# A change to a kernel

A Trainium2 kernel in raw Bass. Each change is traced through the code before it is run; then its result is given, and at the end why.

## The inputs

The reference program's inputs, by name, type and shape:

~~~text
x: float32 [6250, 256]
src: int32 [200000]
dst: int32 [200000]
L0_gnn_W_P_w: float32 [256, 128]
L0_gnn_W_P_b: float32 [128]
L0_gnn_W_pos: float32 [1, 128]
L0_gnn_q1: float32 [128, 128]
L0_gnn_k1: float32 [128, 128]
L0_gnn_v1: float32 [128, 128]
L0_gnn_ln1_s: float32 [128]
L0_gnn_ln1_b: float32 [128]
L0_gnn_q2: float32 [128, 128]
L0_gnn_k2: float32 [128, 128]
L0_gnn_v2: float32 [128, 128]
L0_gnn_ln2_s: float32 [128]
L0_gnn_ln2_b: float32 [128]
L0_gnn_inv_w: float32 [128, 256]
L0_gnn_inv_b: float32 [256]
L0_mix_w_norm1: float32 [256]
L0_mix_w_qkv: float32 [256, 768]
L0_mix_w_out: float32 [256, 256]
L0_mix_b_out: float32 [256]
L0_mix_w_norm2: float32 [256]
L0_ffn_W_gat: float32 [256, 16]
L0_ffn_att_src: float32 [4, 4]
L0_ffn_att_dst: float32 [4, 4]
L0_ffn_b_gat: float32 [16]
L0_ffn_ln_gamma: float32 [16]
L0_ffn_ln_beta: float32 [16]
L0_ffn_W1: float32 [4, 256, 512]
L0_ffn_b1: float32 [4, 512]
L0_ffn_W2: float32 [4, 512, 256]
L0_ffn_b2: float32 [4, 256]
L0_ffn_edge_index: int32 [2, 131072]
~~~

## The kernel

This version passes the check below. Parts that the changes do not touch are left out, as marked.

~~~python
from contextlib import ExitStack, contextmanager
import numpy as np
import concourse.bass as bass
from concourse import mybir
ALU = mybir.AluOpType
ACT = mybir.ActivationFunctionType
AX = mybir.AxisListType.X
AXY = mybir.AxisListType.XY
F32 = mybir.dt.float32
BF16 = mybir.dt.bfloat16
F16 = mybir.dt.float16
I32 = mybir.dt.int32
LANES = 128
PAIR = 2
NODE_TILE = 125
WIDTH = 20
BLOCK = 2 * WIDTH
BUCKETS = 50
RUN = 16
SPANS = 3
SLOTS_F = SPANS * RUN
OWN = 8192
GROUP = 4
SLOTS = 4
# ... lines 25 to 40 left out
class Graph:
    def __init__(self, nc, name, key, other, edges, parts, nodes):
# ... lines 43 to 54 left out
        self.edge_tiles = PAIR * self.pairs
        self.chunks = -(-(self.edge_tiles + SLOTS_F) // LANES)
        self.table = nc.dram_tensor(f"{name}_table", [LANES * LANES * self.chunks], F32, kind="Internal").ap()
# ... lines 58 to 66 left out
def sem_set(nc, ctx, prefix, names):
    handles = ctx.enter_context(semaphores(nc, [f"{prefix}_{n}" for n in names]))
    return dict(zip(names, handles))
def constants(nc, ctx):
    def sb(name, shape, dt=F32):
        return ctx.enter_context(nc.sbuf_tensor(name, shape, dt))
# ... lines 73 to 76 left out
    c.ident16 = sb("ident16", [LANES, LANES], BF16)
# ... lines 78 to 110 left out
def sort_constants(nc, st, pairs):
    def sb(name, shape, dt=F32):
        return st.enter_context(nc.sbuf_tensor(f"sort_{name}", shape, dt))
# ... lines 114 to 124 left out
    s.prev, s.same, s.before = (sb(n, [LANES, GROUPS]) for n in ("prev", "same", "before"))
    with semaphores(nc, ["sort_const_steps"]) as (ready,), nc.Block() as block:
        @block.gpsimd
        def _(pool):
# ... lines 129 to 150 left out
            def keep(mask, rule, pattern, base, by):
                chain(pool.affine_select(out=mask[:], in_=mask[:], compare_op=rule, fill=0.0, base=base,
                                         pattern=pattern, channel_multiplier=by))
# ... lines 154 to 161 left out
def sort_edges(nc, c, s, g):
    p, n, blocks = g.parts, g.groups, g.blocks
    rows = SPANS * LANES
    with ExitStack() as st:
        def sb(name, shape, dt=F32):
            return st.enter_context(nc.sbuf_tensor(f"{g.name}_{name}", shape, dt))
# ... lines 168 to 198 left out
        ps_a, ps_b, ps_c = psum("ps_a", 2), psum("ps_b", 2), psum("ps_c", 1)
# ... lines 200 to 235 left out
        def _(dve):
# ... lines 237 to 308 left out
            for k in range(blocks):
                last = dve.tensor_scalar(past[:, k, :], s.row_no[0:BUCKETS + 1], row0_t[:, 2 * k:2 * k + 1], None,
# ... lines 311 to 366 left out
        def _(act):
            for k in range(blocks):
# ... lines 369 to 372 left out
                act.copy(slot[:, k % 2], slot_i[:, k % 2]).then_inc(m["slot16"], 1)
        @block.tensor
        def _(pe):
# ... lines 376 to 392 left out
            pe.transpose(ps_b[0:BUCKETS, 3 * n:4 * n], tile0[:, 1:], c.ident[0:n, 0:n]).then_inc(m["turned"], 1)
# ... lines 394 to 399 left out
            for a in range(2):
                half = g.pairs // 2
# ... lines 402 to 444 left out
def unpack(nc, st, c, g):
    g.idx = st.enter_context(nc.sbuf_tensor(f"{g.name}_idx", [LANES, g.edge_tiles], I32))
    g.loc = st.enter_context(nc.sbuf_tensor(f"{g.name}_loc", [LANES, g.edge_tiles], BF16))
    per = 4
    rounds = -(-g.edge_tiles // (per * LANES))
    with ExitStack() as us:
# ... lines 451 to 456 left out
        m = sem_set(nc, us, f"{g.name}_un", ["lists_in", "turned", "steps", "taken", "row_ready", "rows_out"])
        block = us.enter_context(nc.Block())
        @block.sync
        def _(sp):
            sp.dma_start(lists[:], g.table.rearrange("(q p l) -> p q l", p=LANES, l=LANES)).then_inc(m["lists_in"], 16)
# ... lines 462 to 475 left out
        def _(dve):
# ... lines 477 to 481 left out
            for r in range(rounds):
# ... lines 483 to 489 left out
                last = dve.tensor_scalar(g.loc[:, a:b], near_r, 1.0, None, ALU.subtract)
# ... lines 491 to 497 left out
def wait(eng, sem, value):
    if not isinstance(value, int) or value > 0:
        eng.wait_ge(sem, value)
# ... lines 501 to 517 left out
def edge_steps(eng, total, parts, beside=None, last=0):
    lags = [lag for lag, _ in parts]
    for n in range(-max(lags), max(total - min(lags), last)):
        for lag, part in parts:
            k = n + lag
            if 0 <= k < total:
                part(k, k // SLOTS, k % SLOTS)
        if beside is not None:
            beside(n)
def node_steps(eng, total, parts):
    pipeline(eng, total, 2, parts)
def load_local(sp, g, local, sems, used, beside=None, last=0):
    def part(k, r, j):
        wait(sp, used, (k - SLOTS) + 1)
        sp.nop(nofuse=True)
# ... lines 533 to 537 left out
def gather_rows(pool, g, rows, source, gathered, used, also=None):
    for k in range(g.edge_tiles // GROUP):
        j = k % SLOTS
        for read in (used, also):
            if read is not None:
                wait(pool, read, (k - SLOTS) + 1)
        for e in range(GROUP):
            t = k * GROUP + e
            pool.indirect_dma_start(rows(j, e), None, source,
                                    bass.IndirectOffsetOnAxis(ap=g.idx[:, t:t + 1], axis=0))\
                .then_inc(gathered[j], 16)
# ... lines 549 to 551 left out
def attend(nc, c, name, g, qs, kv, acc, mix=None):
    with ExitStack() as st:
        def sb(n, shape, dt=F32):
            return st.enter_context(nc.sbuf_tensor(f"{name}_{n}", shape, dt))
# ... lines 556 to 567 left out
        m = sem_set(nc, st, name, ["tiles_in", "one_hots", "near_hots", "q_ready", "prods",
                                   "dots", "clips", "exps", "weighted", "summed", "added"])
        m["gathered"] = c.gathered[name]
        m["local_in"] = st.enter_context(semaphores(nc, [f"{name}_local_in{j}" for j in range(SLOTS)]))
        total = g.edge_tiles // GROUP
        side = Mix(nc, c, st=st, **mix) if mix else None
        last = side.last if side else 0
# ... lines 575 to 578 left out
        def _(sp):
            sp.dma_start(tile_of[:], g.pair_tile.rearrange("(a n) -> a n", a=1)).then_inc(m["tiles_in"], 16)
# ... lines 581 to 587 left out
        def _(pe):
            pe.wait_ge(m["tiles_in"], 16)
# ... lines 590 to 598 left out
            def add_up(k, r, j):
                pe.wait_ge(m["weighted"], k + 1)
                pe.wait_ge(m["one_hots"], k + 1)
                wait(pe, m["added"], 2 * (k - 2) + 2)
# ... lines 603 to 619 left out
        def _(dve):
            dve.wait_ge(m["tiles_in"], 16)
            def dots(k, r, j):
                dve.wait_ge(m["q_ready"], k + 1)
                dve.wait_ge(m["gathered"][j], (r + 1) * (16 * GROUP))
# ... lines 625 to 628 left out
            def one_hot(k, r, j):
                wait(dve, m["summed"], (k - SLOTS) + 1)
# ... lines 631 to 638 left out
            def sum_dots(k, r, j):
                dve.wait_ge(m["prods"], k + 1)
                wait(dve, m["clips"], k - 1)
                dve.tensor_reduce(dots_sb[:, j % 2, :], prod[:].rearrange("p (h d) -> p h d", d=HEAD),
                                  AX, ALU.add).then_inc(m["dots"], 1)
# ... lines 644 to 654 left out
            def add_sums(k, r, j):
                dve.wait_ge(m["summed"], k + 1)
                for p in range(GROUP // PAIR):
                    t = node_tile(dve, k * (GROUP // PAIR) + p)
                    a = at(acc, t)
                    wait(dve, m["added"], 2 * k + p)
                    dve.tensor_tensor(a, a, ps_sum[j % 2][0:NODE_TILE, p * 256:p * 256 + SUMS], ALU.add)\
                        .then_inc(m["added"], 1)
            edge_steps(dve, total, [(0, dots), (2, near_hot), (0, sum_dots), (-1, weigh), (0, clip), (1, one_hot),
                                    (-2, add_sums)], side and (lambda n: side.vector(dve, n)), last)
GIN = 256
# ... lines 666 to 673 left out
MIX_PACE, MIX_BATCH, MIX_RING = 8, 5, 7
class Mix:
    def __init__(self, nc, c, ins, st, X, mean, rstd, mean_rstd, mix_rstd, key_values, key_sums):
        def sb(n, shape, dt=F32):
            return st.enter_context(nc.sbuf_tensor(f"mix_{n}", shape, dt))
        def psum(n):
            return st.enter_context(nc.psum_tensor(f"mix_{n}", [LANES, 512], F32))
        self.c, self.ins, self.X, self.tiles, self.two = c, ins, X, X.shape[1], KC * NODE_TILE
# ... lines 682 to 692 left out
        self.ps_t, self.ps_q, self.ps_o, self.ps_h = (psum(n) for n in ("ps_t", "ps_q", "ps_o", "ps_h"))
        self.m = sem_set(nc, st, "mix", ["w_in", "w_ready", "normed", "turned", "turned_sb", "q_ps", "q_copied",
# ... lines 695 to 697 left out
        self.last = MIX_PACE * (self.tiles - 1) + 21 + MIX_BATCH
    def tile_at(self, n, offset):
        t, late = divmod(n - offset, MIX_PACE)
# ... lines 701 to 705 left out
        m, ins = self.m, self.ins
# ... lines 707 to 713 left out
    def vector(self, dve, n):
# ... lines 715 to 736 left out
        if t is not None:
            dve.wait_ge(m["o_ps"], t + 1)
            wait(dve, m["o_ready"], t)
            dve.tensor_scalar(self.den[:], self.ps_o[:, two:2 * two], 1e-6, None, ALU.add).then_inc(m["den"], 1)
# ... lines 741 to 745 left out
        if t is not None:
            dve.wait_ge(m["inverse"], t + 1)
            wait(dve, m["h_ps"], t)
            dve.tensor_tensor(self.o[:], self.ps_o[:, 0:two], self.den[:], ALU.mult).then_inc(m["o_ready"], 1)
        t = self.tile_at(n, 15)
        if t is not None:
# ... lines 752 to 754 left out
            dve.tensor_tensor(h, h, self.ps_h[0:NODE_TILE, 0:GIN], ALU.add).then_inc(m["h_out"], 1)
# ... lines 756 to 763 left out
        if t is not None:
            dve.wait_ge(m["squared"], t + 1)
            dve.tensor_reduce(at2(self.ms, t), self.square[:], AX, ALU.add).then_inc(m["ms"], 1)
# ... lines 767 to 826 left out
    def scalar(self, act, n):
        m = self.m
        t = self.tile_at(n, 4)
        if t is not None:
            act.wait_ge(m["turned"], t + 1)
            wait(act, m["q_ps"], t)
            act.copy(self.xT[:], self.ps_t[:, 0:self.two].rearrange("p (c n) -> p c n", c=KC))\
                .then_inc(m["turned_sb"], 1)
        t = self.tile_at(n, 6)
        if t is not None:
            act.wait_ge(m["q_ps"], t + 1)
            wait(act, m["q_ready"], t)
            act.copy(self.q_raw[:], self.ps_q[:, 0:self.two]).then_inc(m["q_copied"], 1)
        t = self.tile_at(n, 8)
        if t is not None:
            act.wait_ge(m["q_min"], t + 1)
            act.activation(self.q[:], self.q[:], ACT.Exp).then_inc(m["q_exped"], 1)
        t = self.tile_at(n, 14)
        if t is not None:
            wait(act, m["scaled"], t + 1 - MIX_RING)
            act.nop(nofuse=True)
            wait(act, m["stepped"], t + 1 - MIX_RING)
            act.nop(nofuse=True)
            act.activation(self.H[:, t % MIX_RING], self.X[:, t], ACT.Identity, scale=at2(self.rstd, t),
                           bias=at2(self.mean_rstd, t)).then_inc(m["h_base"], 1)
        b = self.batch_at(n, 18)
        if b is not None:
            a = b * MIX_BATCH
            act.wait_ge(m["ms"], a + MIX_BATCH)
            act.activation(self.ms[:, a:a + MIX_BATCH], self.ms[:, a:a + MIX_BATCH], ACT.Sqrt, scale=1.0 / GIN,
                           bias=self.c.eps6[0:NODE_TILE, :]).then_inc(m["root"], 1)
FH, EXPERTS = 4, 4
FE = FH * EXPERTS
SPLIT = 3
ROW = FE + FH + SPLIT * FH // 2
# ... lines 862 to 867 left out
def enter(nc, c, ins, X, E, qs, kv, acc, mean, rstd, mean_rstd, mix_rstd, key_values, key_sums):
# ... lines 869 to 872 left out
    with ExitStack() as st:
        def sb(n, shape, dt=F32):
            return st.enter_context(nc.sbuf_tensor(f"enter_{n}", shape, dt))
# ... lines 876 to 895 left out
        m = sem_set(nc, st, "enter", ["w_in", "w_ready", "cleared", "chain", "var_ready", "std_ready", "ms_ready",
# ... lines 897 to 912 left out
        def _(sp):
# ... lines 914 to 916 left out
            rows = kv.rearrange("(t p) d -> t p d", p=NODE_TILE)
            for t in range(tiles):
                sp.wait_ge(m["kv_copied"], t + 1)
                sp.nop(nofuse=True)
                sp.dma_start(rows[t], kv_sb[:, t % 2, :]).then_inc(stored[t % 2], 16)
# ... lines 922 to 928 left out
        def _(dve):
            chain = Chain(dve, m["chain"])
            dve.memset(v[:, :, :, LANES:LANES + 1], 1.0).then_inc(m["w_ready"], 1)
            def statistics(t):
                if t % CHUNK == 0:
                    dve.wait_ge(x_in[t // CHUNK], 16)
                last = dve.bn_stats(stats[:, t], X[:, t])
# ... lines 936 to 1053 left out
        def _(act):
# ... lines 1055 to 1068 left out
            def copy_turned(t, h):
                act.wait_ge(m["turned"], t + 1)
                wait(act, m["projected"], t - 1)
                act.copy(xT[:, h], turned_ps.rearrange("p (c n) -> p c n", c=KC)).then_inc(m["turned_sb"], 1)
            def copy_mix_kv(t, h):
# ... lines 1074 to 1078 left out
                act.activation(v[:, h, :, 0:LANES],
                               ps_kv[h][0:NODE_TILE, GIN:2 * GIN].rearrange("p (c n) -> p c n", c=KC), ACT.Identity,
                               scale=at2(ratio, t)).then_inc(m["v_copied"], 1)
            def copy_kv(t, h):
                act.wait_ge(m["qkv"], t + 1)
                act.copy(qs[:, t], ps_p[0:NODE_TILE, 0:D]).then_inc(m["q_copied"], 1)
                wait(act, stored[h], t // 2 * 16)
                act.nop(nofuse=True)
                act.copy(kv_sb[:, h, :], ps_p[0:NODE_TILE, D:3 * D]).then_inc(m["kv_copied"], 1)
# ... lines 1088 to 1110 left out
class Norm:
    def __init__(self, nc, c, name, st, acc, E, scale, shift):
        def sb(n, shape):
            return st.enter_context(nc.sbuf_tensor(f"{name}_{n}", shape, F32))
        self.c, self.acc, self.E, self.scale, self.shift = c, acc, E, scale, shift
# ... lines 1116 to 1118 left out
        self.m = sem_set(nc, st, name, ["w_in", "var_ready", "root_ready", "normed"])
# ... lines 1120 to 1122 left out
    def vector(self, dve, chain, i):
# ... lines 1124 to 1136 left out
        dve.tensor_reduce(var, self.tmp[:], AX, ALU.add).then_inc(m["var_ready"], 1)
# ... lines 1138 to 1144 left out
    def scalar(self, act, i):
        m, a = self.m, slice(i * CHUNK, (i + 1) * CHUNK)
        act.wait_ge(m["var_ready"], i + 1)
        act.activation(self.var[:, a], self.var[:, a], ACT.Sqrt, scale=1.0 / D, bias=self.c.eps6[0:NODE_TILE, :])\
            .then_inc(m["root_ready"], 1)
def between(nc, c, ins, acc, E, qs, kv):
    tiles = E.shape[1]
    chunks = tiles // CHUNK
    with ExitStack() as st:
        def sb(n, shape, dt=F32):
            return st.enter_context(nc.sbuf_tensor(f"between_{n}", shape, dt))
# ... lines 1156 to 1162 left out
        m = sem_set(nc, st, "between", ["w_in", "chain", "cleared", "turned", "turned_sb", "qkv", "q_copied",
# ... lines 1164 to 1167 left out
        def _(sp):
# ... lines 1169 to 1171 left out
            rows = kv.rearrange("(t p) d -> t p d", p=NODE_TILE)
            for t in range(tiles):
                sp.wait_ge(m["kv_copied"], t + 1)
                sp.nop(nofuse=True)
                sp.dma_start(rows[t], kv_sb[:, t % 2, :]).then_inc(stored[t % 2], 16)
# ... lines 1177 to 1208 left out
        def _(act):
            def copy_turned(t, h):
                act.wait_ge(m["turned"], t + 1)
                wait(act, m["qkv"], t - 1)
                act.copy(ET[:, h, :], ps_t[h][:, 0:NODE_TILE]).then_inc(m["turned_sb"], 1)
            def copy_qkv(t, h):
                act.wait_ge(m["qkv"], t + 1)
                act.copy(qs[:, t], ps_p[h][0:NODE_TILE, 0:D]).then_inc(m["q_copied"], 1)
                wait(act, stored[h], t // 2 * 16)
                act.nop(nofuse=True)
                act.copy(kv_sb[:, h, :], ps_p[h][0:NODE_TILE, D:3 * D]).then_inc(m["kv_copied"], 1)
# ... lines 1220 to 1229 left out
def leave(nc, c, ins, acc, E, X, mean, rstd, row, a_dst, best, table, x_rows, x_turned, layer):
    tiles = E.shape[1]
    chunks = tiles // CHUNK
    with ExitStack() as st:
        def sb(n, shape, dt=F32):
            return st.enter_context(nc.sbuf_tensor(f"leave_{n}", shape, dt))
# ... lines 1236 to 1249 left out
        m = sem_set(nc, st, "leave", ["w_in", "chain", "turned", "turned_sb", "x_ps", "added", "var_ready",
# ... lines 1251 to 1255 left out
        def _(sp):
# ... lines 1257 to 1271 left out
            sp.wait_ge(m["rows"], 1)
            sp.dma_start(table.rearrange(TILE_ROWS, p=NODE_TILE), row[:]).then_inc(m["stored"], 16)
# ... lines 1274 to 1278 left out
        def _(pe):
# ... lines 1280 to 1285 left out
            def times_inv(t, h):
                pe.wait_ge(m["turned_sb"], t + 1)
                wait(pe, m["added"], t - 1)
# ... lines 1289 to 1317 left out
        def _(act):
            def copy_turned(t, h):
                act.wait_ge(m["turned"], t + 1)
                wait(act, m["x_ps"], t - 1)
                act.copy(ET[:, h, :], ps_t[h][:, 0:NODE_TILE]).then_inc(m["turned_sb"], 1)
# ... lines 1323 to 1333 left out
            def h_out(t, h):
                act.wait_ge(m["h_ps"], t + 1)
                act.copy(row[:, t, 0:FE], ps_h[h][0:NODE_TILE, 0:FE]).then_inc(m["h_out"], 1)
# ... lines 1337 to 1354 left out
        def _(dve):
            chain = Chain(dve, m["chain"])
            normal.vector(dve, chain, 0)
            for i in range(chunks):
                a = slice(i * CHUNK, (i + 1) * CHUNK)
                for t in range(i * CHUNK, (i + 1) * CHUNK + 1):
                    if t < (i + 1) * CHUNK:
                        dve.wait_ge(m["x_ps"], t + 1)
                        dve.tensor_tensor(X[:, t], X[:, t], ps_x[t % 2][0:NODE_TILE, 0:GIN], ALU.add)\
                            .then_inc(m["added"], 1)
                    if t > i * CHUNK:
                        dve.wait_ge(m["added"], t)
                        last = dve.bn_stats(stats[:, t - 1], X[:, t - 1])
                chain(last)
# ... lines 1369 to 1373 left out
                chain(dve.tensor_scalar(var[:, a], var[:, a], 1.0 / GIN, None, ALU.mult))
# ... lines 1375 to 1379 left out
                                         op0=ALU.mult, op1=ALU.mult).then_inc(m["stats"], 1)
                if i + 1 < chunks:
                    normal.vector(dve, chain, i + 1)
            dve.wait_ge(m["h_out"], tiles)
            dve.wait_ge(m["w_in"], 80)
            for n, sums in ((0, row[:, :, FE:FE + FH]), (1, a_dst[:])):
                chain(dve.tensor_tensor(tmp[:], row[:, :, 0:FE], over(att[:, n, :], tiles), ALU.mult))
                chain(dve.tensor_reduce(sums, tmp[:].rearrange("p t (h e) -> p t h e", e=EXPERTS), AX, ALU.add))
# ... lines 1388 to 1393 stand in the diff
            return st.enter_context(nc.sbuf_tensor(f"max_{n}", shape, dt))
# ... lines 1395 to 1410 stand in the diff
        topped = [m["topped0"], m["topped1"], m["topped2"], m["topped3"]]
        m["gathered"] = c.gathered["max"]
        m["local_in"] = st.enter_context(semaphores(nc, [f"max_local_in{j}" for j in range(SLOTS)]))
        total = g.edge_tiles // GROUP
        layer.buffers(st)
        block = st.enter_context(nc.Block())
        @block.sync
        def _(sp):
            sp.dma_start(tile_of[:], g.pair_tile.rearrange("(a n) -> a n", a=1)).then_inc(m["tiles_in"], 16)
            layer.load_x(sp, 0)
            load_local(sp, g, local, m, m["far_ready"], lambda n: layer.sync(sp, n), layer.last)
# ... lines 1422 to 1446 stand in the diff
        def _(act):
            def copy_a(k, r, j):
# ... lines 1449 to 1480 stand in the diff
                    t = dve.value_load(tile_of[0:1, bass.ds(k * (GROUP // PAIR) + p, 1)], min_val=0,
                                       max_val=g.tiles - 1)
                    wait(dve, m["maxed"], 2 * k + p)
                    dve.tensor_tensor(at(best, t), at(best, t), top[:, j % 2, p, :], ALU.max).then_inc(m["maxed"], 1)
            edge_steps(dve, total, [(1, far_of), (0, tops), (-1, maxes)], lambda n: layer.vector(dve, n), layer.last)
def router_weights(nc, c, row, a_dst, best, node_info, gacc):
    tiles = row.shape[1]
    with ExitStack() as st:
        def sb(n, shape):
            return st.enter_context(nc.sbuf_tensor(f"self_{n}", shape, F32))
        info = sb("info", [NODE_TILE, tiles, 2 * FH])
        rest = sb("rest", [NODE_TILE, tiles, 2 * FH])
        own = sb("own", [NODE_TILE, tiles, FH])
        m = sem_set(nc, st, "self", ["chain", "own_ready", "exp_ready"])
        block = st.enter_context(nc.Block())
        @block.vector
        def _(dve):
            chain = Chain(dve, m["chain"])
            top = info[:, :, FH:2 * FH]
            chain(dve.tensor_tensor(top, best[:], a_dst[:], ALU.add))
            chain(dve.scalar_tensor_tensor(out=top, in0=top, scalar=0.2, in1=top, op0=ALU.mult, op1=ALU.max))
            chain(dve.tensor_tensor(own[:], row[:, :, FE:FE + FH], a_dst[:], ALU.add))
            chain(dve.scalar_tensor_tensor(out=own[:], in0=own[:], scalar=0.2, in1=own[:], op0=ALU.mult, op1=ALU.max))
            dve.tensor_tensor(own[:], own[:], top, ALU.subtract).then_inc(m["own_ready"], 1)
# ... lines 1505 to 1507 left out
            for h in range(FH):
                last = dve.tensor_tensor(gacc[:, :, h * EXPERTS:(h + 1) * EXPERTS],
                                         row[:, :, h * EXPERTS:(h + 1) * EXPERTS],
                                         gacc[:, :, FE + h:FE + h + 1].broadcast_to([NODE_TILE, tiles, EXPERTS]), ALU.mult)
            chain(last)
        @block.scalar
        def _(act):
            act.wait_ge(m["own_ready"], 1)
            act.activation(gacc[:, :, FE:FE + FH], own[:], ACT.Exp).then_inc(m["exp_ready"], 1)
WIDE = 8
SPLIT_SUMS = SPLIT * (FE + FH)
def neighbour_sum(nc, c, g, src_sb, node_info, gacc, ans):
    pairs = WIDE // PAIR
    with ExitStack() as st:
        def sb(n, shape, dt=F32):
            return st.enter_context(nc.sbuf_tensor(f"gs_{n}", shape, dt))
# ... lines 1524 to 1537 left out
        m = sem_set(nc, st, "gs", ["tiles_in", "cleared", "one_hots", "near_hots", "fetched", "info", "sums", "leaky",
# ... lines 1539 to 1541 left out
        total = g.edge_tiles // WIDE
        block = st.enter_context(nc.Block())
        def steps(eng, pieces):
# ... lines 1545 to 1548 left out
        def _(sp):
            sp.dma_start(tile_of[:], g.pair_tile.rearrange("(a n) -> a n", a=1)).then_inc(m["tiles_in"], 16)
# ... lines 1551 to 1561 left out
        def _(pool):
            def weigh(k, r, j):
                pool.wait_ge(m["exps"], k + 1)
                pool.tensor_tensor(vals[:, j % 2, :, 0:FE].rearrange("p e (h x) -> p e h x", h=FH),
                                  src_of(k)[:, :, 0:FE].rearrange("p e (h x) -> p e h x", h=FH),
                                  vals[:, j % 2, :, FE:FE + FH].unsqueeze(3)
                                  .broadcast_to([LANES, WIDE, FH, EXPERTS]), ALU.mult).then_inc(m["weighted"], 1)
# ... lines 1569 to 1578 left out
        def _(pe):
            pe.wait_ge(m["tiles_in"], 16)
# ... lines 1581 to 1594 left out
            def add_up(k, r, j):
                pe.wait_ge(m["split"], k + 1)
                pe.wait_ge(m["one_hots"], k + 1)
                wait(pe, m["added"], pairs * (k - 2) + pairs)
# ... lines 1599 to 1607 left out
        def _(act):
            def exps(k, r, j):
                act.wait_ge(m["less"], k + 1)
                wait(act, m["split"], k - 1)
                act.activation(vals[:, j % 2, :, FE:FE + FH], e_sb[:, j % 2], ACT.Exp).then_inc(m["exps"], 1)
            def high(k, r, j):
                act.wait_ge(m["weighted"], k + 1)
                wait(act, m["summed"], k - 1)
                act.copy(parts[:, j % 2, :, 0, :], vals[:, j % 2]).then_inc(m["high"], 1)
            def middle(k, r, j):
                act.wait_ge(m["rest"], k + 1)
                act.copy(parts[:, j % 2, :, 1, :], rest[:, j % 2]).then_inc(m["middle"], 1)
            steps(act, [(-1, middle), (0, exps), (0, high)])
        @block.vector
        def _(dve):
# ... lines 1623 to 1625 left out
            dve.wait_ge(m["tiles_in"], 16)
            def gather_info(k, r, j):
                dve.wait_ge(m["fetched"], k + 1)
                wait(dve, m["less"], k - 1)
                dve.tensor_reduce(info[:, j % 2], ps_n[j % 2][:, 0:WIDE * SPLIT * 2 * FH]
                                  .rearrange("p (e n f) -> p e f n", e=WIDE, n=SPLIT), AX, ALU.add).then_inc(m["info"], 1)
# ... lines 1632 to 1636 left out
            def one_hot(k, r, j):
                wait(dve, m["summed"], (k - 4) + 1)
                dve.tensor_tensor(hot[:, j], node_no[:], g.loc[:, bass.ds(k * WIDE, WIDE)].unsqueeze(2)
                                  .broadcast_to([LANES, WIDE, NODE_TILE]), ALU.is_equal).then_inc(m["one_hots"], 1)
# ... lines 1641 to 1653 left out
            def add_sum(p):
                def add(k, r, j):
                    t = node_tile(dve, k * pairs + p)
                    dve.wait_ge(m["summed"], k + 1)
                    wait(dve, m["added"], pairs * k + p)
                    dve.tensor_tensor(at(acc3, t), at(acc3, t), ps_sum[j % 2][0:NODE_TILE, p * SPLIT_SUMS:
                                                                              (p + 1) * SPLIT_SUMS], ALU.add)\
                        .then_inc(m["added"], 1)
# ... lines 1662 to 1664 left out
            dve.wait_ge(m["added"], pairs * total)
            for n in range(SPLIT):
                chain(dve.tensor_tensor(gacc[:], gacc[:], acc3[:, :, n * (FE + FH):(n + 1) * (FE + FH)], ALU.add))
def gates(nc, c, ins, gacc, gate, ans):
    tiles = gacc.shape[1]
    with ExitStack() as st:
        def sb(n, shape):
            return st.enter_context(nc.sbuf_tensor(f"gate_{n}", shape, F32))
# ... lines 1673 to 1679 left out
        m = sem_set(nc, st, "gate", ["w_in", "chain", "var_ready", "root_ready", "exp_in", "exp_ready"])
# ... lines 1681 to 1695 left out
        def _(dve):
# ... lines 1697 to 1700 left out
            for h in range(FH):
                last = dve.tensor_tensor(agg[:, :, h * EXPERTS:(h + 1) * EXPERTS],
# ... lines 1703 to 1711 left out
            dve.tensor_reduce(var[:], sq[:], AX, ALU.add).then_inc(m["var_ready"], 1)
# ... lines 1713 to 1730 left out
            dve.tensor_tensor(score[:], score[:], each(mean[:], EXPERTS), ALU.subtract).then_inc(m["exp_in"], 1)
# ... lines 1732 to 1735 left out
            chain(dve.tensor_tensor(gate[:], score[:], each(mean[:], EXPERTS), ALU.mult))
# ... lines 1737 to 1739 left out
PARTS = 2 * EXPERTS
FIRST = 8
class Experts:
    def __init__(self, nc, c, ins, tiles, x_turned, outs, st):
        def sb(n, shape):
            return st.enter_context(nc.sbuf_tensor(f"ex_{n}", shape, F32, side="right"))
        self.nc, self.c, self.ins, self.x_turned, self.outs = nc, c, ins, x_turned, outs
        self.steps = tiles // 2
        self.units = self.steps * PARTS
        self.w1 = sb("w1", [LANES, EXPERTS, KC, HIDDEN])
        self.w2 = sb("w2", [LANES, EXPERTS, HC, GIN])
        self.b1 = sb("b1", [LANES, EXPERTS, HC])
        self.b2 = sb("b2", [NODE_TILE, EXPERTS, GIN])
        self.m = sem_set(nc, st, "ex", ["w_in", "hidden", "gelus", "summed", "added"])
        self.loads = 16 * (2 + 2 * EXPERTS)
        self.last = FIRST + (self.units + 16) * 4 // 3 + 2
    def load_weights(self, sp):
        m, ins = self.m, self.ins
        sp.dma_start(self.w1[:], ins["L0_ffn_W1"].rearrange("e (c p) n -> p e c n", p=LANES)).then_inc(m["w_in"], 16)
        sp.dma_start(self.w2[:], ins["L0_ffn_W2"].rearrange("e (c p) n -> p e c n", p=LANES)).then_inc(m["w_in"], 16)
        for e in range(EXPERTS):
            sp.dma_start(self.b1[:, e, :], ins["L0_ffn_b1"][e].rearrange("(c p) -> p c", p=LANES),
                         allow_slow_non_contiguous=True).then_inc(m["w_in"], 16)
            load_row(sp, self.b2[:, e, :], ins["L0_ffn_b2"][e], m["w_in"])
    def buffers(self, st):
        def sb(n, shape):
# ... lines 1766 to 1772 stand in the diff
        self.saved = st.enter_context(semaphores(self.nc, [f"ex_saved{j}" for j in range(2)]))
    def unit(self, n):
        u = (n - FIRST) * 3 // 4
        return u if n == FIRST or n > FIRST and u != (n - 1 - FIRST) * 3 // 4 else None
    def load_x(self, sp, s):
        wait(sp, self.m["hidden"], PARTS * (s - 1))
        sp.dma_start(self.xT[:, s % 2].rearrange("p t c n -> p t (c n)"),
                     self.x_turned[2 * s:2 * s + 2].rearrange("t p f -> p t f")).then_inc(self.x_in[s % 2], 16)
    def sync(self, sp, n):
        u = self.unit(n)
        if u is None:
            return
# ... lines 1785 to 1798 stand in the diff
            return
        if u == 0:
            pe.wait_ge(m["w_in"], self.loads)
        v = u - 3
        if 0 <= v < self.units:
            e, k = v % PARTS // 2, v % 2
            pe.wait_ge(m["gelus"], v // 2 * 2 + 2)
            wait(pe, m["added"], v)
            for hc in range(HC):
                ins = pe.matmul(self.ps_o[0:NODE_TILE, 0:GIN], self.hid[:, e % 2, hc, k * NODE_TILE:(k + 1) * NODE_TILE],
                                self.w2[:, e, hc, :], start=hc == 0, stop=hc == HC - 1)
            ins.then_inc(m["summed"], 1)
        if u < self.units:
            s, e, k = u // PARTS, u % PARTS // 2, u % 2
            if u % PARTS == 0:
# ... lines 1814 to 1822 left out
    def scalar(self, act, n):
        m, u = self.m, self.unit(n)
        if u is None or u >= self.units:
            return
        if u == 0:
            act.wait_ge(m["w_in"], self.loads)
        e, k = u % PARTS // 2, u % 2
        act.wait_ge(m["hidden"], u + 1)
        wait(act, m["summed"], u // 2 * 2 - 2)
        for i in range(2):
            ins = act.activation(self.hid[:, e % 2, 2 * k + i, :], self.ps_h[:, i * TWO:(i + 1) * TWO], ACT.Gelu,
                                 bias=self.b1[:, e, 2 * k + i:2 * k + i + 1])
        ins.then_inc(m["gelus"], 1)
    def vector(self, dve, n):
        m, u = self.m, self.unit(n)
        if u is None or not 0 <= u - 3 < self.units:
            return
        v = u - 3
# ... lines 1841 to 1852 stand in the diff
        self.nc, self.x_rows, self.outs, self.pairs = nc, x_rows, outs, tiles // 2
        self.early = st.enter_context(nc.sbuf_tensor("ans_early", [NODE_TILE, EARLY, 2, ALL], F32, side="right"))
        self.loaded = st.enter_context(semaphores(nc, [f"ans_loaded{j}" for j in range(HELD)]))
    def more(self, st):
        self.late = st.enter_context(self.nc.sbuf_tensor("ans_late", [NODE_TILE, HELD - EARLY, 2, ALL], F32))
    def slot(self, p):
        j = p % HELD
        return self.early[:, j] if j < EARLY else self.late[:, j - EARLY]
    def load(self, q, p):
        to, done = self.slot(p), self.loaded[p % HELD]
        q.dma_start(to[:, :, 0:EXPERTS * GIN], self.outs[2 * p:2 * p + 2].rearrange("t p f -> p t f")).then_inc(done, 16)
        q.dma_start(to[:, :, EXPERTS * GIN:ALL], self.x_rows.rearrange(TILE_ROWS, p=NODE_TILE)[:, 2 * p:2 * p + 2])\
            .then_inc(done, 16)
def answer(nc, ans, gate, out):
    with ExitStack() as st:
        stored = st.enter_context(semaphores(nc, [f"ans_stored{j}" for j in range(HELD)]))
        m = sem_set(nc, st, "ans", ["added"])
# ... lines 1870 to 1872 left out
        def _(sp):
            for p in range(HELD, pairs):
                sp.wait_ge(stored[p % HELD], 16)
                ans.load(sp, p)
        @block.scalar
        def _(act):
            for p in range(pairs):
                act.wait_ge(m["added"], PARTS * (p + 1))
                act.dma_start(out.rearrange(TILE_ROWS, p=NODE_TILE)[:, 2 * p:2 * p + 2],
                              ans.slot(p)[:, :, EXPERTS * GIN:ALL]).then_inc(stored[p % HELD], 16)
            for j in range(HELD):
                act.wait_ge(stored[j], 16 * len(range(j, pairs, HELD)))
        @block.vector
        def _(dve):
            for p in range(pairs):
                dve.wait_ge(ans.loaded[p % HELD], 32 * (p // HELD + 1))
                for e in range(EXPERTS):
                    for n in range(2):
                        x = ans.slot(p)[:, n, EXPERTS * GIN:ALL]
                        if e:
                            dve.wait_ge(m["added"], PARTS * p + 2 * e + n - 1)
                        dve.scalar_tensor_tensor(out=x, in0=ans.slot(p)[:, n, e * GIN:(e + 1) * GIN],
                                                 scalar=at(gate, 2 * p + n)[:, e:e + 1], in1=x, op0=ALU.mult,
                                                 op1=ALU.add).then_inc(m["added"], 1)
# ... lines 1897 to 1903 stand in the diff
        gnn = Graph(nc, "gnn", ins["src"], ins["dst"], 200000, NODE_TILE, 6250)
        ei = ins["L0_ffn_edge_index"]
        gat = Graph(nc, "gat", ei[1], ei[0], 131072, NODE_TILE, 6250)
        tiles = gnn.tiles
        kv = nc.dram_tensor("kv", [gnn.nodes, 2 * D], F32, kind="Internal").ap()
        x_rows = nc.dram_tensor("x_rows", [gnn.nodes, GIN], F32, kind="Internal").ap()
        x_turned = nc.dram_tensor("x_turned", [tiles, LANES, KC * NODE_TILE], F32, kind="Internal").ap()
        outs = nc.dram_tensor("outs", [tiles, NODE_TILE, EXPERTS * GIN], F32, kind="Internal").ap()
        rows = nc.dram_tensor("rows", [gnn.nodes, ROW], F32, kind="Internal").ap()
        place(nc, c, (gnn, gat))
        def sb(stack, name, shape, dt=F32):
            return stack.enter_context(nc.sbuf_tensor(name, shape, dt))
        mean, rstd = (sb(ctx, n, [NODE_TILE, tiles]) for n in ("mean", "rstd"))
        routed = ctx.enter_context(ExitStack())
        weights, x_stack = ExitStack(), ExitStack()
        X = sb(x_stack, "X", [NODE_TILE, tiles, GIN])
        with ExitStack() as gs:
# ... lines 1921 to 1933 left out
                attend(nc, c, "att2", gnn, qs, kv, acc)
            row, a_dst, best = (routed.enter_context(nc.sbuf_tensor(n, [NODE_TILE, tiles, width], F32, side="right"))
                                for n, width in (("row", ROW), ("a_dst", FH), ("best", FH)))
            layer = Experts(nc, c, ins, tiles, x_turned, outs, weights)
            leave(nc, c, ins, acc, E, X, mean, rstd, row, a_dst, best, rows, x_rows, x_turned, layer)
        x_stack.close()
        gate = sb(ctx, "gate", [NODE_TILE, tiles, EXPERTS])
        with ExitStack() as gs:
# ... lines 1942 to 1948 stand in the diff
                router_weights(nc, c, row, a_dst, best, node_info, gacc)
                ans = Answer(nc, ctx, x_rows, outs, tiles)
                neighbour_sum(nc, c, gat, src_sb, node_info, gacc, ans)
            ans.more(gs)
            gates(nc, c, ins, gacc, gate, ans)
            answer(nc, ans, gate, out)
def kernel(**inputs):
    import concourse.bacc as bacc
    from concourse.bass_utils import run_bass_kernel_spmd as run
    nc = bacc.Bacc("TRN2", target_bir_lowering=False, num_devices=1)
    arrays, ins = {}, {}
# ... lines 1960 to 1962 left out
        ins[name] = nc.dram_tensor(f"in_{name}", a.shape, mybir.dt.from_np(a.dtype), kind="ExternalInput").ap()
# ... lines 1964 to 1967 left out
~~~

## The check

Each version is built for the chip and then run in the instruction-level simulator with its race detector on. The run must end, and the outputs must be finite and agree with the reference within bounds. A version can fail by a data race, a semaphore race, a deadlock, NaN or inf, wrong values, a read of memory that it has not written, or a refusal by the build. The simulator fills memory that was never written with NaN and refuses most reads of bytes that still belong to an earlier tile. The race detector takes semaphore waits and drains, with what follows from them, as order. Queue order serves between TensorE's matmuls and transposes, except in the row-tile case below; on another engine it does not order a compute instruction's write after an earlier compute instruction's read, whatever the distance. It also counts as data races, when nothing orders them, two engines on one PSUM bank and 32-partition quadrant, reads included; two matmuls from different row tiles of one tiling mode into one bank and quadrant; and two Pool instructions in which different Q7 cores both read or both write the same 16 partitions, the cores being counted from each operand's start partition. A wait on an engine's compute instruction covers its earlier compute instructions. Most reads of SBUF or PSUM bytes last written under another tensor's name are refused, padding included.

## Change 1, to the kernel above

~~~diff
--- before.py
+++ after.py
@@ -1388,6 +1388,7 @@
             parts = row[:, :, FE + FH:ROW].bitcast(BF16)
             split3(dve, chain, [parts[:, :, n * FH:(n + 1) * FH] for n in range(SPLIT)], row[:, :, FE:FE + FH], rest[:])
             dve.tensor_copy(best[:], row[:, :, FE:FE + FH]).then_inc(m["rows"], 1)
+AHEAD = 12
 def neighbour_max(nc, c, g, table, best, src_sb, layer):
     with ExitStack() as st:
         def sb(n, shape, dt=F32):
@@ -1395,16 +1396,14 @@
         def psum(n, count, dt=F32):
             return [st.enter_context(nc.psum_tensor(f"max_{n}{h}", [LANES, 2048 // (4 if dt == F32 else 2)], dt))
                     for h in range(count)]
-        rows = sb("rows", [LANES, SLOTS, GROUP, ROW])
         local = sb("local", [NODE_TILE, SLOTS, GROUP * LANES], BF16)
         far = sb("far", [NODE_TILE, 2, GROUP * LANES], BF16)
         a_t = sb("a_t", [SPLIT * FH, 2, GROUP * LANES], BF16)
-        junk = sb("junk", [NODE_TILE, 2, 8, PAIR * LANES], BF16)
         top = sb("top", [NODE_TILE, 2, GROUP // PAIR, FH])
         tile_of = sb("tile_of", [1, g.pairs], I32)
         ps_a = psum("ps_a", 2, BF16)
         ps_b = psum("ps_b", 4)
-        m = sem_set(nc, st, "max", ["tiles_in", "far_ready", "a_turned", "a_sb", "kept",
+        m = sem_set(nc, st, "max", ["tiles_in", "far_ready", "a_turned", "a_sb",
                                     "tops", "maxed"] + [f"spread{n}" for n in range(4)] +
                     [f"topped{n}" for n in range(4)])
         spread = [m["spread0"], m["spread1"], m["spread2"], m["spread3"]]
@@ -1422,25 +1421,35 @@
             layer.saved_all(sp)
         @block.gpsimd
         def _(pool):
-            gather_rows(pool, g, lambda j, e: rows[:, j, e, :], table, m["gathered"], used=m["a_turned"],
-                        also=m["kept"])
+            for k in range(total):
+                wait(pool, m["a_turned"], (k - AHEAD) + 1)
+                for t in range(k * GROUP, (k + 1) * GROUP):
+                    pool.indirect_dma_start(src_sb[:, t, :], None, table,
+                                            bass.IndirectOffsetOnAxis(ap=g.idx[:, t:t + 1], axis=0))\
+                        .then_inc(m["gathered"][k % AHEAD], 16)
         @block.tensor
         def _(pe):
             def turn_a(k, r, j):
-                pe.wait_ge(m["gathered"][j], (r + 1) * (16 * GROUP))
+                pe.wait_ge(m["gathered"][k % AHEAD], (k // AHEAD + 1) * (16 * GROUP))
                 wait(pe, m["a_sb"], k - 1)
                 for e in range(GROUP):
                     ins = pe.transpose(ps_a[j % 2][0:SPLIT * FH, e * LANES:(e + 1) * LANES],
-                                       rows[:, j, e, FE + FH:ROW].bitcast(BF16), c.ident16[:])
+                                       src_sb[:, k * GROUP + e, FE + FH:ROW].bitcast(BF16), c.ident16[:])
                 ins.then_inc(m["a_turned"], 1)
             def spread_a(k, r, j):
                 pe.wait_ge(m["a_sb"], k + 1)
+                pe.wait_ge(m["far_ready"], k + 1)
                 for n in range(4):
+                    own = slice(n // 2 * 256, (n // 2 + 1) * 256)
                     wait(pe, topped[n], k)
+                    pe.matmul(ps_b[n][0:NODE_TILE, :].rearrange("p (i e) -> p i e", i=2),
+                              c.ident16[0:NODE_TILE, 0:NODE_TILE],
+                              far[:, j % 2, own].unsqueeze(1).broadcast_to([NODE_TILE, 2, PAIR * LANES]),
+                              start=True, stop=False)
                     for i in range(2):
                         head = n % 2 * 2 + i
                         ins = pe.matmul(ps_b[n][0:NODE_TILE, i * 256:(i + 1) * 256], c.pick_head[:, head, :],
-                                        a_t[:, j % 2, n // 2 * 256:(n // 2 + 1) * 256], start=True, stop=True)
+                                        a_t[:, j % 2, own], start=False, stop=i == 1)
                     ins.then_inc(spread[n], 1)
             edge_steps(pe, total, [(0, spread_a), (1, turn_a)], lambda n: layer.tensor(pe, n), layer.last)
         @block.scalar
@@ -1449,32 +1458,22 @@
                 act.wait_ge(m["a_turned"], k + 1)
                 wait(act, m["spread3"], k - 1)
                 act.copy(a_t[:, j % 2, :], ps_a[j % 2][0:SPLIT * FH, 0:GROUP * LANES]).then_inc(m["a_sb"], 1)
-            def keep(k, r, j):
-                act.wait_ge(m["gathered"][j], (r + 1) * (16 * GROUP))
-                act.nop(nofuse=True)
-                act.copy(src_sb[:, bass.ds(k * GROUP, GROUP), :], rows[:, j, :, 0:FE + FH]).then_inc(m["kept"], 1)
-            edge_steps(act, total, [(1, copy_a), (0, keep)], lambda n: layer.scalar(act, n), layer.last)
+            edge_steps(act, total, [(1, copy_a)], lambda n: layer.scalar(act, n), layer.last)
         @block.vector
         def _(dve):
             dve.wait_ge(m["tiles_in"], 16)
             def far_of(k, r, j):
                 dve.wait_ge(m["local_in"][j], (r + 1) * 16)
-                wait(dve, m["topped3"], k - 1)
+                wait(dve, m["spread3"], k - 1)
                 dve.tensor_scalar(far[:, j % 2, :], local[:, j], c.lane_no[0:NODE_TILE, :], -1e30, ALU.not_equal,
                                   ALU.mult).then_inc(m["far_ready"], 1)
             def tops(k, r, j):
-                dve.wait_ge(m["far_ready"], k + 1)
                 wait(dve, m["maxed"], 2 * (k - 2) + 2)
                 for n in range(4):
                     dve.wait_ge(spread[n], k + 1)
-                    dve.nop(nofuse=True)
-                    for i in range(2):
-                        head = n % 2 * 2 + i
-                        ins = dve.tensor_tensor_reduce(
-                            out=junk[:, j % 2, 2 * n + i, :], in0=far[:, j % 2, n // 2 * 256:(n // 2 + 1) * 256],
-                            in1=ps_b[n][0:NODE_TILE, i * 256:(i + 1) * 256], scale=1.0, scalar=-1e30,
-                            op0=ALU.add, op1=ALU.max, accum_out=top[:, j % 2, n // 2, head:head + 1])
-                    ins.then_inc(topped[n], 1)
+                    dve.tensor_reduce(top[:, j % 2, n // 2, n % 2 * 2:n % 2 * 2 + 2],
+                                      ps_b[n][0:NODE_TILE, :].rearrange("p (i e) -> p i e", i=2), AX, ALU.max)\
+                        .then_inc(topped[n], 1)
             def maxes(k, r, j):
                 dve.wait_ge(m["topped3"], k + 1)
                 for p in range(GROUP // PAIR):
@@ -1766,7 +1765,7 @@
             return st.enter_context(self.nc.sbuf_tensor(f"ex_{n}", shape, F32))
         self.xT = sb("xT", [LANES, 2, 2, KC, NODE_TILE])
         self.hid = sb("hid", [LANES, 2, HC, TWO])
-        self.y = sb("y", [NODE_TILE, 2, 2, EXPERTS, GIN])
+        self.y = sb("y", [NODE_TILE, 2, 2, 2, GIN])
         self.ps_h, self.ps_o = (st.enter_context(self.nc.psum_tensor(f"ex_{n}", [LANES, 512], F32))
                                 for n in ("ps_h", "ps_o"))
         self.x_in = st.enter_context(semaphores(self.nc, [f"ex_x_in{j}" for j in range(2)]))
@@ -1785,14 +1784,15 @@
         s, late = divmod(u - 4, PARTS)
         if late == 0 and 0 < s + 1 < self.steps:
             self.load_x(sp, s + 1)
-        s, late = divmod(u - 15, PARTS)
-        if late == 0 and 0 <= s < self.steps:
-            sp.wait_ge(self.m["added"], PARTS * (s + 1))
-            sp.dma_start(self.outs[2 * s:2 * s + 2].rearrange("t p f -> p t f"),
-                         self.y[:, s % 2].rearrange("p t e d -> p t (e d)")).then_inc(self.saved[s % 2], 16)
+        half, late = divmod(u - 10, PARTS // 2)
+        if late == 0 and 0 <= half < 2 * self.steps:
+            s, e = half // 2, half % 2 * 2
+            sp.wait_ge(self.m["added"], PARTS // 2 * (half + 1))
+            sp.dma_start(self.outs[2 * s:2 * s + 2, :, e * GIN:(e + 2) * GIN].rearrange("t p f -> p t f"),
+                         self.y[:, half % 2].rearrange("p t e d -> p t (e d)")).then_inc(self.saved[half % 2], 16)
     def saved_all(self, sp):
         for j in range(2):
-            sp.wait_ge(self.saved[j], 16 * len(range(j, self.steps, 2)))
+            sp.wait_ge(self.saved[j], 16 * self.steps)
     def tensor(self, pe, n):
         m, u = self.m, self.unit(n)
         if u is None:
@@ -1841,12 +1841,13 @@
         s, e, k = v // PARTS, v % PARTS // 2, v % 2
         if v == 0:
             dve.wait_ge(m["w_in"], self.loads)
-        if v % PARTS == 0:
-            wait(dve, self.saved[s % 2], 16 * (s // 2))
+        half = v // (PARTS // 2)
+        if v % (PARTS // 2) == 0:
+            wait(dve, self.saved[half % 2], 16 * (half // 2))
         dve.wait_ge(m["summed"], v + 1)
-        dve.tensor_tensor(self.y[:, s % 2, k, e, :], self.ps_o[0:NODE_TILE, 0:GIN], self.b2[:, e, :], ALU.add)\
+        dve.tensor_tensor(self.y[:, half % 2, k, e % 2, :], self.ps_o[0:NODE_TILE, 0:GIN], self.b2[:, e, :], ALU.add)\
             .then_inc(m["added"], 1)
-EARLY, HELD = 4, 16
+EARLY, HELD = 2, 16
 ALL = (EXPERTS + 1) * GIN
 class Answer:
     def __init__(self, nc, st, x_rows, outs, tiles):
@@ -1897,7 +1898,7 @@
 def program(nc, ins, out):
     with ExitStack() as ctx:
         moved = {n: ctx.enter_context(nc.semaphore(f"{n}_moved")) for n in ("gnn", "gat")}
-        gathered = {n: [ctx.enter_context(nc.semaphore(f"{n}_gathered{j}")) for j in range(SLOTS)]
+        gathered = {n: [ctx.enter_context(nc.semaphore(f"{n}_gathered{j}")) for j in range(AHEAD if n == "max" else SLOTS)]
                     for n in ("att1", "att2", "max")}
         c = constants(nc, ctx)
         c.moved, c.gathered = moved, gathered
@@ -1942,7 +1943,7 @@
             gacc = sb(gs, "gacc", [NODE_TILE, tiles, FE + FH])
             node_info = sb(gs, "node_info", [NODE_TILE, tiles, SPLIT, 2 * FH], BF16)
             with ExitStack() as edges:
-                src_sb = sb(edges, "src_sb", [LANES, gat.edge_tiles, FE + FH])
+                src_sb = sb(edges, "src_sb", [LANES, gat.edge_tiles, ROW])
                 unpack(nc, edges, c, gat)
                 neighbour_max(nc, c, gat, rows, best, src_sb, layer)
                 weights.close()
~~~

### Trace

1. The hunks, in order.
- `AHEAD = 12` is new.
- In `neighbour_max`, `rows`, `junk` and semaphore `kept` go.
- Pool gathers straight into `src_sb[:, t, :]` on `gathered[k % AHEAD]`.
- `turn_a` reads `src_sb`.
- `spread_a` adds an identity matmul of `far` into each `ps_b[n]`, and the head matmuls become `start=False`.
- ACT loses `keep`.
- `far_of` waits on `spread3` instead of `topped3`.
- `tops` becomes one `tensor_reduce` per bank.
- `Experts.y` shrinks to `[NODE_TILE, 2, 2, 2, GIN]`, and stores, `saved` counts and waits go by half steps.
- `EARLY` goes from 4 to 2.
- `max` gets 12 gather semaphores.
- `src_sb` widens from 20 to `ROW` = 16+4+6 = 26 floats.

2. Gather shapes. A table row is `ROW` floats and `src_sb[:, t, :]` is [128, 26], so they match. The transpose input `src_sb[:, k*GROUP+e, FE+FH:ROW].bitcast(BF16)` is 6 floats, or 12 bf16, and fills `ps_a[..][0:12, ...]`. With `total = g.edge_tiles // GROUP`, the tiles k*4 to k*4+3 stay inside the tensor.

3. Can two gather groups mix on one semaphore? Group 0 brings `gathered[0]` to 64. Group 12 uses it again only after `wait(pool, m["a_turned"], (k - AHEAD) + 1)`, that is a_turned ≥ 1. That increment follows `turn_a(0)`, which waited for gathered[0] ≥ 64. PE then expects (12//12+1)*64 = 128. For k = 30 the slot is 6, Pool waits a_turned ≥ 19, which is group 18 turned, and PE waits 3*64 = 192. Full counts are always waited, one group per semaphore in flight, as the Trainium skill's DMA page asks. The first twelve groups need no wait because each is the first group on its own semaphore; their destinations are distinct too, and nothing in the block has used them. Closed.

4. Could 48 gathers in flight overrun the descriptor rings? The skill gives 16 KiB per partition of carveout and 16 partitions for each of rx and tx: 262144/16 = 16384 descriptors a side. 48 gathers of about 128 rows are 6144, before the completion entries. That stays inside.

5. Who orders `src_sb` for later readers? ACT's `keep` and its `gathered` wait are gone, together with Pool's wait on `kept`. PE waits the full count of every group up to the last in `turn_a`, and the block ends before `neighbour_sum` starts. No slot of `src_sb` is written twice, so no write-after-read remains. The visible reader takes `src_of(k)[:, :, 0:FE]`, which is unchanged by the width. The definition of `src_of` and its other uses are left out.

6. PSUM arithmetic. The output of the first matmul is [125, 2, 256] fp32, 512 columns, exactly one bank. The moving operand is `far[:, j % 2, own]`, 256 columns repeated by a step of 0, on 125 partitions. The stationary is ident16[0:125, 0:125], and both are bf16. `start=True` clears all four quadrants of the bank and sets the bits of all 512 columns. The head matmuls with `start=False` add into columns 0:256 and 256:512, with neither clearing the other. Bank n is `ps_b[n]` alone, with no second open group. The i = 0 half never has stop set. The skill says `last_mm` has no observable effect, so this changes no bytes.

7. Are the two matmul kinds different row tiles in one bank? The identity one has K = 125 and spans the full rows; the head one has K = 12 from partition 0. Both start at row 0. Two different row tiles of one tiling mode would need different start rows in equal tiles, which these are not. Their row ranges overlap, and the skill states that matmuls complete in program order. That closes it as far as the rules given reach.

8. Values. For a non-matching edge the bank holds about -1e30, and adding a small score leaves it. For a matching edge it holds 0 and then the three-part sum. The identity's zeros times -1e30 are zeros, so no inf or NaN arises. `tensor_reduce` over the last axis of [125, 2, 256] gives two values, written to `n % 2 * 2 : +2`, the same heads as `head = n % 2 * 2 + i`, with edge half n // 2. A node without a match gets about -1e30, the role the old scalar played. DVE may read PSUM, and one PSUM input is legal.

9. Waits around `far` and `ps_b`. `far_of(k)` rewrites slot k%2 after spread3 ≥ k-1, which is group k-2 complete; the increment on bank 3's last matmul covers the earlier PE reads. `spread_a(k)` waits far_ready ≥ k+1, covering the write. DVE no longer reads `far`, so losing the `topped3` wait frees nothing needed. Bank n is rewritten after topped[n] ≥ k and read after spread[n] ≥ k+1. `top` slot k%2 is rewritten after maxed ≥ 2(k-2)+2. `copy_a` still waits spread3 ≥ k-1.

10. Could those waits form a cycle? At step n DVE runs far_of(n+1), tops(n), maxes(n-1). far_of(n+1) needs spread of n-1. PE needs far_ready ≥ n, done at DVE step n-2, and topped[n'] ≥ n-1, which is tops(n-2). spread_a(n) needs a_sb n+1, from copy_a(n), which needs turn_a(n), issued at PE step n-1. Pool leads by 12. None of these waits points to a later step, and PE's point to earlier ones.

11. Experts by halves. v = 0..3 is half 0 (e = 0, 1), slot 0; v = 4..7 is half 1 (e = 2, 3), slot 1; v = 8 is half 2 in slot 0 and waits saved[0] ≥ 16. SP stores half 0 at u = 10 after added ≥ 4. With s = half // 2 and e = half % 2 * 2, columns e*GIN to (e+2)*GIN are 512 floats, matching `y`'s (e d) = 2*256. A middle half, 25, gives s = 12, e = 2, saved[1] needed ≥ 16*12. For 50 tiles steps = 25, so halves are 0..49, 25 per semaphore, and `saved_all` waits 16*25. The last store falls at u = 10+196 = 206. The loop reaches `last` = 8 + 216*4//3 + 2 = 298, so n = 296 gives u = 216. It is issued.

12. The slack is now small: is there a deadlock between DVE at v = 8 and SP? v = 8 is u = 11, n = 23; SP's store is u = 10, n = 22, needing added ≥ 4, from v = 3 (u = 6). SP must also pass its local loads up to n = 22. With lag L the load k = 22+L waits far_ready ≥ 22+L-3, that is far_of(18+L), at DVE step 17+L. Through L = 5 this is step 22 at most, before DVE blocks at 23. The lag line is left out; with four slots a larger one would hardly be chosen. `load_x(2)` at u = 12 comes after the store and needs hidden ≥ 8 only.

13. Space in `neighbour_max`. Growth is 24 bytes per edge tile; removals are 1664 + 16384 + 8192 = 26240. With roughly 1124 to 1128 edge tiles the net is under 1 KiB. In `neighbour_sum` growth of about 27 KB meets 20480 less of `ans_early`. Early plus late stay 16 slots in total. Full totals depend on omitted buffers. Semaphores rise by eight less one. Preload loops for `early` are left out; `slot` and `more` follow `EARLY`.

14. Forecast. No race, miscount or illegal operand appears. The riskiest new access is the reuse of `gathered[k % AHEAD]` with direct writes to `src_sb`, closed by `wait(pool, m["a_turned"], (k - AHEAD) + 1)`. What remains is the unseen space total and the unseen uses of the wider `src_sb`. A pass is expected.

Verdict before the run: it passes the check (chance of passing: 82 in 100).

### Result

The version passed the check. It also gave the right result on a Trainium2 chip.

## Why change 1 passed

A near version failed with a semaphore race:

~~~text
SemaphoreRace: PE (I-116330) waits for semaphore $110 max_gathered0 >= 64, which can be met by Pool (I-112945) (incremented it to 16), Pool (I-112948) (incremented it to 32), Pool (I-112951) (incremented it to 48), Pool (I-112954) (incremented it to 64) and also by Pool (I-112951) (incremented it to 48), Pool (I-112954) (incremented it to 64), Pool (I-112993) (incremented it to 80), Pool (I-112996) (incremented it to 96): on hardware the wait may pass after either.
~~~

From that version to this one:

~~~diff
--- before.py
+++ after.py
@@ -1389,4 +1389,5 @@
             split3(dve, chain, [parts[:, :, n * FH:(n + 1) * FH] for n in range(SPLIT)], row[:, :, FE:FE + FH], rest[:])
             dve.tensor_copy(best[:], row[:, :, FE:FE + FH]).then_inc(m["rows"], 1)
+AHEAD = 12
 def neighbour_max(nc, c, g, table, best, src_sb, layer):
     with ExitStack() as st:
@@ -1421,12 +1422,14 @@
         @block.gpsimd
         def _(pool):
-            for t in range(g.edge_tiles):
-                pool.indirect_dma_start(src_sb[:, t, :], None, table,
-                                        bass.IndirectOffsetOnAxis(ap=g.idx[:, t:t + 1], axis=0))\
-                    .then_inc(m["gathered"][t // GROUP % SLOTS], 16)
+            for k in range(total):
+                wait(pool, m["a_turned"], (k - AHEAD) + 1)
+                for t in range(k * GROUP, (k + 1) * GROUP):
+                    pool.indirect_dma_start(src_sb[:, t, :], None, table,
+                                            bass.IndirectOffsetOnAxis(ap=g.idx[:, t:t + 1], axis=0))\
+                        .then_inc(m["gathered"][k % AHEAD], 16)
         @block.tensor
         def _(pe):
             def turn_a(k, r, j):
-                pe.wait_ge(m["gathered"][j], (r + 1) * (16 * GROUP))
+                pe.wait_ge(m["gathered"][k % AHEAD], (k // AHEAD + 1) * (16 * GROUP))
                 wait(pe, m["a_sb"], k - 1)
                 for e in range(GROUP):
@@ -1896,5 +1899,5 @@
     with ExitStack() as ctx:
         moved = {n: ctx.enter_context(nc.semaphore(f"{n}_moved")) for n in ("gnn", "gat")}
-        gathered = {n: [ctx.enter_context(nc.semaphore(f"{n}_gathered{j}")) for j in range(SLOTS)]
+        gathered = {n: [ctx.enter_context(nc.semaphore(f"{n}_gathered{j}")) for j in range(AHEAD if n == "max" else SLOTS)]
                     for n in ("att1", "att2", "max")}
         c = constants(nc, ctx)
~~~

The fragile place is the reuse of a gather semaphore. Gathers now write straight into `src_sb`, so no buffer slot forces Pool to hold back; only the counts need it. The near version had no wait on Pool and used `t // GROUP % SLOTS`. In its message the ids go up by 3 per gather: I-112945 to I-112954 are tiles 0 to 3 (group 0), while I-112993 and I-112996 are 48 and 51 ids on, tiles 16 and 17 (group 4), on the same semaphore. PE's `>= 64` could be met by two gathers of group 0 and two of group 4, with tiles 0 and 1 not landed. The deciding rule is in the message, and the DMA skill page gives the same hazard: two DMAs in flight on one semaphore can fill each other's count.

Here group 12 is the next user of `gathered[0]`, and `wait(pool, m["a_turned"], (k - AHEAD) + 1)` makes Pool wait for `a_turned >= 1`. That increment follows `turn_a(0)`, which has already passed its wait for 64. Each later group is held in the same way, and PE's threshold `(k // AHEAD + 1) * (16 * GROUP)` matches the twelve semaphores made in `program`. The version passed the check and gave the right result on a chip.

The trace in hindsight. The forecast was right. Step 3 decided it: group 12 waits for `a_turned` 1, and k = 30 uses slot 6, Pool wait 19 and PE count 192, all of which recount correctly. Step 13 is false where it counts `junk` as 16384 bytes per partition, but it is `[NODE_TILE, 2, 8, PAIR * LANES]` in `BF16`, which is 8192. The removals are 1664 + 8192 + 8192 = 18048, so with the step's own 1124 to 1128 edge tiles `neighbour_max` grows by about 9 KB and not by under 1 KiB; the version still fitted. The half-step stores in step 11 also recount: 25 stores per semaphore, the last at u = 206, before u = 216. Step 13 took "roughly 1124 to 1128 edge tiles" from no printed line, and steps 5, 12 and 13 leaned on the omitted `src_of`, load lag, buffer totals and preload loops. The pass settles the doubts about space, a deadlock and the wider `src_sb` for this version.

To carry over. When gathers stop sharing a buffer ring and go straight to their final place, check that the issuing engine still waits for a semaphore's previous group to land, or for the consumer's wait on that group, before incrementing that semaphore again, and that the ring length agrees in issuer, waiter and allocation.
